# A change to a kernel

A Trainium2 kernel in Tile for eight cores. Each change is traced through the code before it is run; then its result is given, and at the end why.

## The inputs

From the reference program:

~~~python
kernel_name = 'mk_prb_d1_jaxref_r2_d10c29'
_drawn_inputs = setup_float32
def setup_float32(seed: int=0):
    np.random.seed(seed)
    _w = jnp.asarray
    def _L0_attn_setup():
        import jax, jax.numpy as jnp
        import numpy as np
        B, S, D, H = (4, 1024, 512, 16)
        HD = D // H
        key = jax.random.key(0)
        ks = jax.random.split(key, 5)
        s = 1.0 / np.sqrt(D)
        return {'x': jax.random.normal(ks[0], (B, S, D), dtype=jnp.float32), 'W_attn': jax.random.normal(ks[1], (D, 3 * D), dtype=jnp.float32) * s, 'b_attn': jnp.zeros((3 * D,), dtype=jnp.float32), 'W_proj': jax.random.normal(ks[2], (D, D), dtype=jnp.float32) * s, 'b_proj': jnp.zeros((D,), dtype=jnp.float32)}
    _L0_attn_in = _L0_attn_setup()
    def _L0_ffn_setup():
        import jax, jax.numpy as jnp
        import numpy as np
        BLOCK = 16
        _GRID = jnp.array([0.0, 0.5, 1.0, 1.5, 2.0, 3.0, 4.0, 6.0], dtype=jnp.float32)
        _MID = jnp.array([0.25, 0.75, 1.25, 1.75, 2.5, 3.5, 5.0], dtype=jnp.float32)
        def fp4_quant_dequant(x):
            shape = x.shape
            xb = x.reshape(shape[:-1] + (shape[-1] // BLOCK, BLOCK))
            scale = jnp.max(jnp.abs(xb), axis=-1, keepdims=True) / 6.0
            scale = jnp.maximum(scale, jnp.float32(1e-12))
            xn = xb / scale
            idx = jnp.searchsorted(_MID, jnp.abs(xn))
            q = _GRID[idx] * jnp.sign(xn) * scale
            return q.reshape(shape)
        def fp4_linear(x, w):
            xq = fp4_quant_dequant(x)
            wq = fp4_quant_dequant(w)
            return jnp.einsum('bsk,nk->bsn', xq, wq)
        key = jax.random.key(0)
        k1, k2, k3, k4 = jax.random.split(key, 4)
        H, I = (512, 1408)
        x = jax.random.normal(k1, (4, 2048, H), dtype=jnp.float32)
        w_gate = jax.random.normal(k2, (I, H), dtype=jnp.float32) * 0.02
        w_up = jax.random.normal(k3, (I, H), dtype=jnp.float32) * 0.02
        w_down = jax.random.normal(k4, (H, I), dtype=jnp.float32) * 0.02
        return {'x': x, 'w_gate': w_gate, 'w_up': w_up, 'w_down': w_down}
    _L0_ffn_in = _L0_ffn_setup()
    _d = {'L0_attn_x': _L0_attn_in['x'], 'L0_attn_W_attn': _L0_attn_in['W_attn'], 'L0_attn_b_attn': _L0_attn_in['b_attn'], 'L0_attn_W_proj': _L0_attn_in['W_proj'], 'L0_attn_b_proj': _L0_attn_in['b_proj'], 'L0_ffn_w_gate': _L0_ffn_in['w_gate'], 'L0_ffn_w_up': _L0_ffn_in['w_up'], 'L0_ffn_w_down': _L0_ffn_in['w_down']}
    _x0 = _d['L0_attn_x']
    _d['L0_attn_x'] = jax.random.normal(jax.random.fold_in(jax.random.key(0), 1), (8, 1024, 512), dtype=_x0.dtype)
    del _x0
    return _d
def setup_float32(seed=0):
    import zlib
    import numpy as np
    out = dict(_drawn_inputs(seed))
    spreads = {'L0_attn_b_attn': (0.0, 0.1), 'L0_attn_b_proj': (0.0, 0.1)}
    factors = {}
    for name, (base, spread) in spreads.items():
        noise = np.random.default_rng([zlib.crc32(name.encode()), seed]).standard_normal(out[name].shape)
        drawn = base * np.exp(spread * noise) if base else spread * noise
        out[name] = jnp.asarray(drawn.astype(out[name].dtype))
    for name, factor in factors.items():
        out[name] = (out[name] * factor).astype(out[name].dtype)
    return out
def setup_inputs():
    return {k: jnp.asarray(v).astype(jnp.bfloat16) for k, v in setup_float32(0).items()}
~~~

## The kernel

This version passes the check below.

~~~python
from contextlib import ExitStack
import concourse.bass as bass
from concourse import mybir
from concourse.masks import make_identity
BF = mybir.dt.bfloat16
F = mybir.dt.float32
I16 = mybir.dt.int16
I32 = mybir.dt.int32
A = mybir.AluOpType
ACT = mybir.ActivationFunctionType
X = mybir.AxisListType.X
S, D, H, HD, I = 1024, 512, 16, 32, 1408
NT = S // 128
SCALE = HD ** -0.5
SAFE = 110000.0
RG = [list(range(8))]
def input_shard_spec():
    mesh = ("core_a", "core_b", "hbm")
    return {
        "L0_attn_x": (mesh, None, None),
        "L0_ffn_w_gate": (mesh, None),
        "L0_ffn_w_up": (mesh, None),
        "L0_ffn_w_down": (mesh, None),
    }
def quant_chain(nc, pool, src, dst, G, B, tag, floor=1e-12, off=False):
    N = G * 16 * B
    def v4(t, n=16):
        return t[:, : G * n * B].rearrange("p (g e b) -> p g e b", g=G, b=B)
    t0 = pool.tile([128, N], BF, name=f"q0{tag}")
    t1 = pool.tile([128, N], BF, name=f"q1{tag}")
    t2 = pool.tile([128, N], BF, name=f"q2{tag}")
    mm = pool.tile([128, N // 2], BF, name=f"q3{tag}")
    sc = pool.tile([128, G * B], BF, name=f"q4{tag}")
    rf = pool.tile([128, G * B], BF, name=f"q5{tag}")
    a = v4(t0)
    nc.vector.tensor_scalar(t0[:].bitcast(I16), src.bitcast(I16), 0x7FFF, None, op0=A.bitwise_and)
    yield
    m = v4(mm, 8)
    nc.vector.tensor_tensor(m, a[:, :, 0:8, :], a[:, :, 8:16, :], op=A.max)
    yield
    nc.vector.tensor_tensor(m[:, :, 0:4, :], m[:, :, 0:4, :], m[:, :, 4:8, :], op=A.max)
    nc.vector.tensor_tensor(m[:, :, 0:2, :], m[:, :, 0:2, :], m[:, :, 2:4, :], op=A.max)
    yield
    nc.vector.tensor_tensor(m[:, :, 0:1, :], m[:, :, 0:1, :], m[:, :, 1:2, :], op=A.max)
    s3 = sc[:].rearrange("p (g b) -> p g b", g=G)
    nc.vector.tensor_scalar(s3, m[:, :, 0, :], 1.0 / 6.0, floor, op0=A.mult, op1=A.max)
    with nc.allow_low_precision(reason="block scale reciprocal, rounded to bf16"):
        nc.vector.reciprocal(rf[:], sc[:])
    yield
    sb = s3[:, :, None, :].to_broadcast([128, G, 16, B])
    rb = rf[:].rearrange("p (g b) -> p g b", g=G)[:, :, None, :].to_broadcast([128, G, 16, B])
    srcv = src.rearrange("p (g e b) -> p g e b", g=G, b=B)
    nc.vector.tensor_tensor(v4(t1), srcv, rb, op=A.mult)
    yield
    nc.vector.tensor_scalar(t0[:].bitcast(I16), t1[:].bitcast(I16), 0x7F80, None, op0=A.bitwise_and)
    nc.vector.tensor_scalar(t0[:], t0[:], 1.0, 96.0, op0=A.max, op1=A.mult)
    yield
    nc.vector.tensor_tensor(t2[:], t1[:], t0[:], op=A.add)
    yield
    nc.vector.tensor_tensor(t2[:], t2[:], t0[:], op=A.subtract)
    yield
    eng = nc.gpsimd if off else nc.vector
    eng.tensor_tensor(dst.rearrange("p (g e b) -> p g e b", g=G, b=B), v4(t2), sb, op=A.mult)
    yield
def drain(gen):
    for _ in gen:
        pass
def kernel(tc, ins, outs):
    body(tc, ins, outs, force_slow=False)
def body(tc, ins, outs, force_slow):
    nc = tc.nc
    out = outs[0]
    x = ins["L0_attn_x"]
    es = ExitStack()
    with es:
        sb = es.enter_context(tc.sbuf_pool(name="sb", bufs=1))
        wallg = sb.tile([128, 8, 1408], BF, name="wallg")
        walld = sb.tile([128, 8, 704], BF, name="walld")
        xt = sb.tile([128, NT, 512], BF, name="xt")
        wpt = sb.tile([128, 4, 512], BF, name="wpt")
        xqT = sb.tile([128, 4, S], BF, name="xqT")
        qk = sb.tile([128, 8, S], BF, name="qk")
        vv = sb.tile([128, NT, H, 33], BF, name="vv")
        xc = sb.tile([128, NT, 512], F, name="xc")
        xn = sb.tile([128, NT, 512], BF, name="xn")
        sendg = sb.tile([128, 1408], BF, name="sendg")
        sendd = sb.tile([128, 704], BF, name="sendd")
        cb = sb.tile([128, 512], F, name="cb")
        flag = sb.tile([1, 1], I32, name="flag")
        ident = sb.tile([128, 128], BF, name="ident")
        dags = [nc.dram_tensor(f"ag{t}", [8, 128, 512], BF) for t in range(NT)]
        cc = es.enter_context(
            tc.collective(replica_groups=RG, shared_outs=[wallg[:], walld[:]] + [d[:] for d in dags], sems=NT + 2)
        )
        def tp(pool, dst, src, t0, t1, eng):
            for t in range(t0, t1, 2):
                pt = pool.tile([128, 4, 256], BF, name="pt")
                for u in range(2):
                    for kc in range(4):
                        nc.tensor.transpose(
                            pt[:, kc, 128 * u : 128 * u + 128], src[:, t + u, 128 * kc : 128 * kc + 128], ident[:]
                        )
                if eng is nc.scalar:
                    nc.scalar.copy(dst[:, :, 128 * t : 128 * t + 256], pt[:])
                else:
                    nc.vector.tensor_copy(dst[:, :, 128 * t : 128 * t + 256], pt[:])
        with tc.sbuf_pool(name="pa", bufs=1) as pa, tc.psum_pool(name="ppa", bufs=3) as ppa:
            gu = pa.tile([128, 3, 512], BF, name="gu")
            wd = pa.tile([128, 704], BF, name="wd")
            wat = pa.tile([128, 4, 1536], BF, name="wat")
            brow = pa.tile([12, 128], BF, name="brow")
            bprow = pa.tile([1, 512], BF, name="bprow")
            nc.gpsimd.memset(gu[64:128, 2, :], 0.0)
            xr = x[:, :, :].rearrange("o (t p) d -> p (o t) d", p=128)
            wg, wu = ins["L0_ffn_w_gate"], ins["L0_ffn_w_up"]
            wdn = ins["L0_ffn_w_down"]
            nc.sync.dma_start(out=xt[:, 0:2, :], in_=xr[:, 0:2, :])
            nc.scalar.dma_start(out=xt[:, 2:4, :], in_=xr[:, 2:4, :])
            nc.sync.dma_start(out=gu[:, 0, :], in_=wg[0:128, :])
            nc.scalar.dma_start(out=gu[48:128, 1, :], in_=wu[0:80, :])
            nc.sync.dma_start(out=gu[0:48, 1, :], in_=wg[128:176, :])
            nc.scalar.dma_start(out=gu[0:96, 2, :], in_=wu[80:176, :])
            nc.sync.dma_start(out=xt[:, 4:8, :], in_=xr[:, 4:8, :])
            nc.sync.dma_start(out=wd[0:64, :], in_=wdn[:, 0:704])
            nc.sync.dma_start(out=wd[64:128, :], in_=wdn[:, 704:1408])
            wsrc = ins["L0_attn_W_attn"][:, :].rearrange("(b kc el) n -> el b kc n", kc=4, el=4)
            for el in range(4):
                nc.sync.dma_start(out=wat[32 * el : 32 * el + 32, :, :], in_=wsrc[el])
            nc.sync.dma_start(out=brow[:], in_=ins["L0_attn_b_attn"][:].rearrange("(c p) -> c p", p=128))
            nc.sync.dma_start(out=bprow[:], in_=ins["L0_attn_b_proj"][:].rearrange("(o n) -> o n", o=1))
            nc.sync.dma_start(out=wpt[:], in_=ins["L0_attn_W_proj"][:, :].rearrange("(k p) n -> p k n", p=128))
            make_identity(nc, ident[:])
            mhalf = pa.tile([128, NT], F, name="mhalf")
            nc.gpsimd.memset(mhalf[:], -0.5)
            ones = pa.tile([1, 128], BF, name="ones")
            nc.gpsimd.memset(ones[:], 1.0)
            blk = pa.tile([128, 4], BF, name="blk")
            nc.gpsimd.memset(blk[:], 0.0)
            for h in range(4):
                nc.gpsimd.memset(blk[32 * h : 32 * h + 32, h : h + 1], 1.0)
            st = pa.tile([128, NT, 6], F, name="st")
            ag = pa.tile([128, NT, 2], F, name="ag")
            rs = pa.tile([128, NT], F, name="rs")
            nb = pa.tile([128, NT], F, name="nb")
            xnT = pa.tile([128, 4, S], BF, name="xnT")
            def stats(t0, t1):
                for t in range(t0, t1):
                    nc.vector.bn_stats(st[:, t, :], xt[:, t, :])
                    nc.vector.bn_aggr(ag[:, t, :], st[:, t, :])
                nc.vector.tensor_scalar(rs[:, t0:t1], ag[:, t0:t1, 1], 1e-5, None, op0=A.add)
                nc.gpsimd.tensor_tensor(rs[:, t0:t1], rs[:, t0:t1], mhalf[:, t0:t1], op=A.pow)
                nc.vector.scalar_tensor_tensor(
                    nb[:, t0:t1], ag[:, t0:t1, 0], -1.0, rs[:, t0:t1], op0=A.mult, op1=A.mult
                )
            def apply(t, eng):
                o = xn[:, t, :].rearrange("p (e b) -> p b e", e=16)
                i = xt[:, t, :].rearrange("p (b e) -> p b e", e=16)
                if eng is nc.scalar:
                    nc.scalar.activation(o, i, ACT.Identity, scale=rs[:, t : t + 1], bias=nb[:, t : t + 1])
                else:
                    nc.vector.tensor_scalar(o, i, rs[:, t : t + 1], nb[:, t : t + 1], op0=A.mult, op1=A.add)
            bps = ppa.tile([128, 12], BF, name="pt")
            nc.tensor.transpose(bps[:], brow[:], ident[0:12, 0:12])
            bcol = pa.tile([128, 8], F, name="bcol")
            bvb = pa.tile([128, 4, 128], BF, name="bvb")
            wp = pa.tile([128, 2240], BF, name="wp")
            wq = pa.tile([128, 2240], BF, name="wq")
            stats(0, 4)
            for t in range(4):
                apply(t, nc.vector if t % 2 else nc.scalar)
            tp(ppa, xnT, xn, 0, 2, nc.scalar)
            tp(ppa, xnT, xn, 2, 4, nc.vector)
            nc.vector.tensor_copy(bcol[:], bps[:, 0:8])
            for k in range(3):
                nc.scalar.copy(
                    wp[:, 512 * k : 512 * k + 512].rearrange("p (e b) -> p b e", e=16),
                    gu[:, k, :].rearrange("p (b e) -> p b e", e=16),
                )
            nq = ppa.tile([128, 256], F, name="nq", bufs=1)
            sqs = [pa.tile([128, S], BF, name=f"sq{c}") for c in range(8)]
            def qk_chunk(c, hf):
                ps = ppa.tile([128, 512], F, name="mm")
                for kc in range(4):
                    nc.tensor.matmul(
                        ps[:],
                        wat[:, kc, 128 * c : 128 * c + 128],
                        xnT[:, kc, 512 * hf : 512 * hf + 512],
                        start=kc == 0,
                        stop=kc == 3,
                    )
                cs = slice(512 * hf, 512 * hf + 512)
                nc.scalar.activation(qk[:, c, cs], ps[:], ACT.Identity, bias=bcol[:, c : c + 1])
                nc.gpsimd.tensor_tensor(sqs[c][:, cs], qk[:, c, cs], qk[:, c, cs], op=A.mult)
            def norms(c, hf):
                for t in range(4 * hf, 4 * hf + 4):
                    j = 32 * c + 4 * t
                    nc.tensor.matmul(
                        nq[:, j : j + 4],
                        sqs[c][:, 128 * t : 128 * t + 128],
                        blk[:],
                        start=(c == 0 and t == 0),
                        stop=True,
                        skip_group_check=True,
                    )
            def v_tile(t):
                ps = ppa.tile([128, 512], F, name="mm")
                for kc in range(4):
                    nc.tensor.matmul(
                        ps[:],
                        xnT[:, kc, 128 * t : 128 * t + 128],
                        wat[:, kc, 1024:1536],
                        start=kc == 0,
                        stop=kc == 3,
                    )
                nc.scalar.copy(vv[:, t, :, 0:32], ps[:].rearrange("p (h d) -> p h d", d=32))
                nc.gpsimd.memset(vv[:, t, :, 32:33], 1.0)
            stats(4, 8)
            for c in range(4):
                qk_chunk(c, 0)
            for t in range(4, 8):
                apply(t, nc.vector)
            for c in range(4, 8):
                qk_chunk(c, 0)
            tp(ppa, xnT, xn, 4, 8, nc.vector)
            drain(quant_chain(nc, pa, wp[:, 0:1536], wq[:, 0:1536], 3, 32, "w"))
            nc.scalar.copy(
                wp[:, 1536:2240].rearrange("p (e b) -> p b e", e=16),
                wd[:].rearrange("p (b e) -> p b e", e=16),
            )
            for c in range(0, 4):
                qk_chunk(c, 1)
                norms(c, 0)
            for kp in range(2):
                pt = ppa.tile([128, 1024], BF, name="pt")
                for kk in range(2):
                    kc = 2 * kp + kk
                    for k in range(3):
                        n = 128 if k < 2 else 96
                        nc.tensor.transpose(
                            pt[:, 352 * kk + 128 * k : 352 * kk + 128 * k + n],
                            wq[0:n, 512 * k + 128 * kc : 512 * k + 128 * kc + 128],
                            ident[0:n, 0:n],
                        )
                nc.vector.tensor_copy(
                    sendg[:, 704 * kp : 704 * kp + 704].rearrange("p (k e b) -> p k e b", k=4, b=11),
                    pt[:, 0:704].rearrange("p (k b e) -> p k e b", k=4, b=11),
                )
            inc = cc.remote_dma_broadcast_einops(
                wallg[:], sendg[:], remote_sem=cc.sems[NT], repeat="R p f -> S p R f"
            )
            cc.wait_inc(cc.sems[NT], inc, acquire=[wallg[:]])
            for c in range(4, 8):
                qk_chunk(c, 1)
                norms(c, 0)
            drain(quant_chain(nc, pa, wp[:, 1536:2240], wq[:, 1536:2240], 1, 44, "d"))
            for t in range(4):
                v_tile(t)
                norms(2 * t, 1)
                norms(2 * t + 1, 1)
            pt = ppa.tile([128, 1024], BF, name="pt")
            dq = wq[:, 1536:2240]
            for c in range(5):
                nc.tensor.transpose(pt[:, 64 * c : 64 * c + 64], dq[0:64, 128 * c : 128 * c + 128], ident[0:64, 0:64])
            nc.tensor.transpose(pt[0:64, 320:384], dq[0:64, 640:704], ident[0:64, 0:64])
            pt2 = ppa.tile([128, 1024], BF, name="pt")
            nc.tensor.transpose(pt2[64:128, 0:64], dq[64:128, 0:64], ident[64:128, 64:128])
            for c in range(5):
                o = 64 + 128 * c
                nc.tensor.transpose(
                    pt2[:, 64 * c + 64 : 64 * c + 128], dq[64:128, o : o + 128], ident[64:128, 64:128]
                )
            for dst, src in (
                (sendd[:, 0:320], pt[:, 0:320]),
                (sendd[0:64, 320:384], pt[0:64, 320:384]),
                (sendd[64:128, 320:384], pt2[64:128, 0:64]),
                (sendd[:, 384:704], pt2[:, 64:384]),
            ):
                nc.vector.tensor_scalar(dst, src, 0.5, None, op0=A.mult)
            inc = cc.remote_dma_broadcast_einops(
                walld[:], sendd[:], remote_sem=cc.sems[NT + 1], repeat="R p f -> S p R f"
            )
            cc.wait_inc(cc.sems[NT + 1], inc, acquire=[walld[:]])
            xq = pa.tile([128, 4, 512], BF, name="xq")
            qx = quant_chain(
                nc, pa, xn[:, 0:4, :].rearrange("p t d -> p (t d)"), xq[:].rearrange("p t d -> p (t d)"), 4, 32, "x"
            )
            next(qx)
            nc.vector.tensor_copy(bvb[:], bps[:, 8:12, None].to_broadcast([128, 4, 128]))
            for t in range(4, 8):
                v_tile(t)
            m2 = pa.tile([128, 2], BF, name="m2")
            nc.vector.tensor_reduce(m2[:], nq[:].rearrange("p (a n) -> p a n", a=2), axis=X, op=A.max)
            mt = ppa.tile([1, 256], F, name="mm")
            nc.tensor.matmul(mt[:, 0:128], m2[:, 0:1], ident[:], start=True, stop=True)
            nc.tensor.matmul(mt[:, 128:256], m2[:, 1:2], ident[:], start=False, stop=True, skip_group_check=True)
            mx = pa.tile([1, 2], F, name="mx")
            nc.vector.tensor_reduce(mx[:], mt[:].rearrange("p (a n) -> p a n", a=2), axis=X, op=A.max)
            pr = pa.tile([1, 1], F, name="pr")
            nc.vector.tensor_tensor(pr[:], mx[:, 0:1], mx[:, 1:2], op=A.mult)
            nc.vector.tensor_scalar(flag[:], pr[:], -1.0 if force_slow else SAFE, None, op0=A.is_le)
            cbp = ppa.tile([128, 512], F, name="mm")
            for c in range(4):
                nc.tensor.matmul(cbp[:], bvb[:, c, :], wpt[:, c, :], start=c == 0, stop=False)
            nc.tensor.matmul(cbp[:], ones[:], bprow[:], start=False, stop=True)
            nc.vector.tensor_copy(cb[:], cbp[:])
            for t in range(NT):
                nc.gpsimd.tensor_tensor(xc[:, t, :], xt[:, t, :], cb[:], op=A.add)
            drain(qx)
            tp(ppa, xqT, xq, 0, 2, nc.scalar)
            tp(ppa, xqT, xq, 2, 4, nc.scalar)
        safe = nc.values_load(flag[0:1, 0:1], min_val=0, max_val=1)
        with tc.If(safe == 0):
            with tc.sbuf_pool(name="psl", bufs=2) as sl, tc.psum_pool(name="pps", bufs=1) as pps:
                for qt in range(NT):
                    ys = sl.tile([128, 512], BF, name="ys")
                    K = 128 * (qt + 1)
                    for h in range(H):
                        c, r = h // 4, 32 * (h % 4)
                        sp = pps.tile([128, 1024], F, name="sp")
                        for k0 in range(0, K, 512):
                            k1 = min(K, k0 + 512)
                            nc.tensor.matmul(
                                sp[:, k0:k1],
                                qk[r : r + 32, c, 128 * qt : 128 * qt + 128],
                                qk[r : r + 32, 4 + c, k0:k1],
                                start=True,
                                stop=True,
                            )
                        ss = sl.tile([128, 1024], F, name="ss")
                        nc.vector.tensor_copy(ss[:, 0:K], sp[:, 0:K])
                        nc.gpsimd.affine_select(
                            ss[:, K - 128 : K], ss[:, K - 128 : K], pattern=[[-1, 128]], compare_op=A.is_ge,
                            fill=-1e38, base=0, channel_multiplier=1,
                        )
                        nm = sl.tile([128, 1], F, name="nm")
                        nc.vector.tensor_reduce(nm[:], ss[:, 0:K], axis=X, op=A.max)
                        nc.vector.tensor_scalar(nm[:], nm[:], -SCALE, None, op0=A.mult)
                        pb = sl.tile([128, 1024], BF, name="pb")
                        ls = sl.tile([128, 1], F, name="ls")
                        nc.scalar.activation(
                            pb[:, 0:K], ss[:, 0:K], ACT.Exp, bias=nm[:], scale=SCALE, accum_out=ls[:]
                        )
                        ptp = pps.tile([128, 1024], BF, name="ptp")
                        for k in range(qt + 1):
                            nc.tensor.transpose(
                                ptp[:, 128 * k : 128 * k + 128], pb[:, 128 * k : 128 * k + 128], ident[:]
                            )
                        pts = sl.tile([128, 1024], BF, name="pts")
                        nc.vector.tensor_copy(pts[:, 0:K], ptp[:, 0:K])
                        yp = pps.tile([128, 32], F, name="yp")
                        for k in range(qt + 1):
                            nc.tensor.matmul(
                                yp[:], pts[:, 128 * k : 128 * k + 128], vv[:, k, h, 0:32], start=k == 0, stop=k == qt
                            )
                        nc.vector.reciprocal(ls[:], ls[:])
                        nc.vector.tensor_scalar(ys[:, 32 * h : 32 * h + 32], yp[:], ls[:], None, op0=A.mult)
                    ytp = pps.tile([128, 512], BF, name="ytp")
                    for kc in range(4):
                        nc.tensor.transpose(
                            ytp[:, 128 * kc : 128 * kc + 128], ys[:, 128 * kc : 128 * kc + 128], ident[:]
                        )
                    yts = sl.tile([128, 512], BF, name="yts")
                    nc.vector.tensor_copy(yts[:], ytp[:])
                    op = pps.tile([128, 512], F, name="op")
                    for kc in range(4):
                        nc.tensor.matmul(
                            op[:], yts[:, 128 * kc : 128 * kc + 128], wpt[:, kc, :], start=kc == 0, stop=kc == 3
                        )
                    nc.vector.tensor_tensor(xc[:, qt, :], xc[:, qt, :], op[:], op=A.add)
                nc.vector.memset(qk[:, 0:4, :], 0.0)
                nc.vector.memset(vv[:, :, :, 0:32], 0.0)
        pb2 = es.enter_context(tc.sbuf_pool(name="pb2", bufs=2))
        pp = es.enter_context(tc.psum_pool(name="pp", bufs=1))
        pid = nc.sync.partition_id()
        ys = {}
        hTs = {}
        hbs = {}
        y_ready = set()
        def attention(tiles):
            t0, nt = tiles[0], len(tiles)
            q0, W = 128 * t0, 128 * nt
            nk = t0 + nt
            ya = pb2.tile([128, nt, 512], BF, name=f"ya{t0}", bufs=1)
            for j, t in enumerate(tiles):
                ys[t] = ya[:, j, :]
            steps = [(c, k) for c in range(4) for k in range(nk)]
            live = {}
            av = None
            LAG = 2
            for i in range(len(steps) + LAG):
                if i < len(steps):
                    c, k = steps[i]
                    lo = max(0, 128 * k - q0)
                    sp = pp.tile([128, 4, 512], F, name="sp")
                    for u in range(4):
                        nc.tensor.matmul(
                            sp[:, u, lo:W],
                            qk[32 * u : 32 * u + 32, 4 + c, 128 * k : 128 * k + 128],
                            qk[32 * u : 32 * u + 32, c, q0 + lo : q0 + W],
                            start=True,
                            stop=True,
                        )
                    pe = pb2.tile([128, 4, 384], BF, name="pe", bufs=4)
                    for u in (0, 2):
                        nc.scalar.activation(
                            pe[:, u : u + 2, lo:W], sp[:, u : u + 2, lo:W], ACT.Exp, scale=SCALE
                        )
                    if 128 * k >= q0:
                        nc.gpsimd.affine_select(
                            pe[:, :, lo : lo + 128], pe[:, :, lo : lo + 128], pattern=[[0, 4], [1, 128]],
                            compare_op=A.is_ge, fill=0.0, base=0, channel_multiplier=-1,
                        )
                    live[i] = pe
                if i >= LAG:
                    c, k = steps[i - LAG]
                    pe = live.pop(i - LAG)
                    if k == 0:
                        av = pp.tile([128, 3, 4, 33], F, name="av")
                    for j in range(max(0, k - t0), nt):
                        for u in range(4):
                            nc.tensor.matmul(
                                av[:, j, u, :],
                                pe[:, u, 128 * j : 128 * j + 128],
                                vv[:, k, 4 * c + u, :],
                                start=(k == 0 and j == 0 and u == 0),
                                stop=True,
                                skip_group_check=True,
                            )
                    if k == nk - 1:
                        rl = pb2.tile([128, 3, 4], F, name="rl")
                        nc.vector.reciprocal(rl[:, 0:nt, :], av[:, 0:nt, :, 32])
                        nc.vector.tensor_tensor(
                            ya[:, :, 128 * c : 128 * c + 128].rearrange("p t (u d) -> p t u d", u=4),
                            av[:, 0:nt, :, 0:32],
                            rl[:, 0:nt, :, None].to_broadcast([128, nt, 4, 32]),
                            op=A.mult,
                        )
                        if c == 3:
                            y_ready.update(tiles)
                yield
        def gate_up(t):
            hb = pb2.tile([128, 1408], BF, name="hb")
            hbs[t] = hb
            hv = hb[:].rearrange("p (f e b) -> p f e b", f=2, e=16)
            for g in range(4):
                gp = pp.tile([128, 352], F, name="gp")
                up = pp.tile([128, 352], F, name="up")
                for dst, o in ((gp, 0), (up, 176)):
                    for kc in range(4):
                        nc.tensor.matmul(
                            dst[:].rearrange("p (r n) -> p r n", r=2),
                            xqT[:, kc, 128 * t : 128 * t + 128],
                            wallg[:, 2 * g : 2 * g + 2, 352 * kc + o : 352 * kc + o + 176],
                            start=kc == 0,
                            stop=kc == 3,
                        )
                    if o == 0:
                        th = pb2.tile([128, 352], BF, name="th")
                        nc.scalar.activation(th[:], gp[:], ACT.Tanh, scale=0.5)
                        h1 = pb2.tile([128, 352], BF, name="h1")
                        nc.vector.scalar_tensor_tensor(h1[:], th[:], 1.0, gp[:], op0=A.add, op1=A.mult)
                        yield
                bo = 22 * (g % 2)
                nc.vector.tensor_tensor(
                    hv[:, g // 2, :, bo : bo + 22].rearrange("p e (r b) -> p e r b", r=2),
                    h1[:].rearrange("p (r e b) -> p e r b", r=2, e=16),
                    up[:].rearrange("p (r e b) -> p e r b", r=2, e=16),
                    op=A.mult,
                )
                yield
        def down(t, po, last):
            for c in range(11):
                nc.tensor.matmul(
                    po[:].rearrange("p (r n) -> p r n", r=8),
                    hTs[t][:, c, :],
                    walld[:, :, 64 * c : 64 * c + 64],
                    start=c == 0,
                    stop=last and c == 10,
                )
                if c % 3 == 2:
                    yield
        def send_out(t, po):
            ot = pb2.tile([128, 512], BF, name="ot", bufs=4)
            nc.vector.tensor_tensor(ot[:], po[:], xc[:, t, :], op=A.add)
            d = dags[t]
            sem = cc.sems[t]
            inc = cc.remote_dma_broadcast_einops(d[:], ot[:], remote_sem=sem, repeat="R p f -> S R p f")
            cc.wait_inc(sem, inc, acquire=[d[:]])
            with tc.If(pid == 0):
                nc.sync.dma_start(out=out[:, 128 * t : 128 * t + 128, :], in_=d[:])
        def y_transposed(t):
            pt = pp.tile([128, 4, 128], BF, name="ms")
            for kc in range(4):
                nc.tensor.transpose(pt[:, kc, :], ys[t][:, 128 * kc : 128 * kc + 128], ident[:])
            yT = pb2.tile([128, 4, 128], BF, name="yT")
            nc.vector.tensor_copy(yT[:], pt[:])
            return yT
        def project(po, yT, first):
            for kc in range(4):
                nc.tensor.matmul(po[:], yT[:, kc, :], wpt[:, kc, :], start=first and kc == 0, stop=kc == 3)
        early = []
        def ffn_rest(t):
            hq = pb2.tile([128, 1408], BF, name="hq")
            yield from quant_chain(nc, pb2, hbs[t][:], hq[:], 2, 44, "h", floor=2e-12)
            hT = pb2.tile([128, 11, 128], BF, name="hT")
            for c0, c1 in ((0, 6), (6, 11)):
                pt = pp.tile([128, 6, 128], BF, name="ms")
                for c in range(c0, c1):
                    nc.tensor.transpose(pt[:, c - c0, :], hq[:, 128 * c : 128 * c + 128], ident[:])
                nc.vector.tensor_copy(hT[:, c0:c1, :], pt[:, 0 : c1 - c0, :])
                yield
            hTs[t] = hT
            combined = t >= 4
            while combined and t not in y_ready:
                yield "blocked"
            if combined:
                yT = y_transposed(t)
                yield
            po = pp.tile([128, 512], F, name="ms")
            yield from down(t, po, not combined)
            if combined:
                project(po, yT, False)
                yield
                send_out(t, po)
            else:
                nc.vector.tensor_tensor(xc[:, t, :], xc[:, t, :], po[:], op=A.add)
                early.append(t)
            yield
        def second_half():
            xq = pb2.tile([128, 4, 512], BF, name="xq2", bufs=1)
            yield from quant_chain(
                nc, pb2, xn[:, 4:8, :].rearrange("p t d -> p (t d)"), xq[:].rearrange("p t d -> p (t d)"), 4, 32, "y"
            )
            for t in range(4, 8, 2):
                pt = pp.tile([128, 4, 256], BF, name="ms")
                for u in range(2):
                    for kc in range(4):
                        nc.tensor.transpose(
                            pt[:, kc, 128 * u : 128 * u + 128], xq[:, t - 4 + u, 128 * kc : 128 * kc + 128], ident[:]
                        )
                nc.vector.tensor_copy(xqT[:, :, 128 * t : 128 * t + 256], pt[:])
                yield
        def finish(t):
            yT = y_transposed(t)
            yield
            po = pp.tile([128, 512], F, name="ms")
            project(po, yT, True)
            yield
            send_out(t, po)
            yield
        def chain(*gens):
            for g in gens:
                yield from g()
        order = [0, 1, 2, 3, 5, 6, 7, 4]
        fa = chain(*[(lambda t=t: gate_up(t)) for t in order])
        fb = chain(
            lambda: ffn_rest(0),
            second_half,
            *[(lambda t=t: ffn_rest(t)) for t in order[1:]],
            lambda: finish(2),
            lambda: finish(3),
        )
        att = chain(lambda: attention([5, 6, 7]), lambda: attention([2, 3, 4]), lambda: attention([0, 1]))
        n_att = 34 + 22 + 10
        n_fa = 64
        n_fb = 4 * 16 + 4 * 17 + 12 + 6
        lead = 9
        da = db = 0
        for i in range(n_att):
            next(att, None)
            a_goal = min(n_fa, lead + (n_fa * (i + 1)) // (n_att - 14))
            while da < a_goal:
                next(fa, None)
                da += 1
            b_goal = min(n_fb, (n_fb * max(0, i - 2)) // (n_att - 6))
            while db < b_goal:
                r = next(fb, "end")
                if r in ("end", "blocked"):
                    break
                db += 1
        drain(fa)
        drain(fb)
        drain(finish(0))
        drain(finish(1))
~~~

## The check

Each version is built for the chip and then run in the instruction-level simulator with its race detector on. The run must end, and the outputs must be finite and agree with the reference within bounds. A version can fail by a data race, a semaphore race, a deadlock, NaN or inf, wrong values, a read of memory that it has not written, or a refusal by the build. The simulator fills memory that was never written with NaN and refuses most reads of bytes that still belong to an earlier tile. Tile gives a tile its slot at its first write; tiles of one tag take their slots in the order in which the code first writes them, while other ready work may be reordered; a deadlock over slots is found when the kernel is built.

## Change 1, to the kernel above

~~~diff
--- before.py
+++ after.py
@@ -104,31 +104,46 @@
                     nc.scalar.copy(dst[:, :, 128 * t : 128 * t + 256], pt[:])
                 else:
                     nc.vector.tensor_copy(dst[:, :, 128 * t : 128 * t + 256], pt[:])
-        with tc.sbuf_pool(name="pa", bufs=1) as pa, tc.psum_pool(name="ppa", bufs=3) as ppa:
+        with (
+            tc.manual_schedule(
+                engines={
+                    mybir.EngineType.PE,
+                    mybir.EngineType.Activation,
+                    mybir.EngineType.DVE,
+                    mybir.EngineType.Pool,
+                    mybir.EngineType.SP,
+                }
+            ),
+            tc.sbuf_pool(name="pa", bufs=1) as pa,
+            tc.psum_pool(name="ppa", bufs=3) as ppa,
+        ):
             gu = pa.tile([128, 3, 512], BF, name="gu")
             wd = pa.tile([128, 704], BF, name="wd")
             wat = pa.tile([128, 4, 1536], BF, name="wat")
             brow = pa.tile([12, 128], BF, name="brow")
             bprow = pa.tile([1, 512], BF, name="bprow")
-            nc.gpsimd.memset(gu[64:128, 2, :], 0.0)
+            nc.vector.memset(gu[64:128, 2, :], 0.0)
             xr = x[:, :, :].rearrange("o (t p) d -> p (o t) d", p=128)
             wg, wu = ins["L0_ffn_w_gate"], ins["L0_ffn_w_up"]
             wdn = ins["L0_ffn_w_down"]
+            wsrc = ins["L0_attn_W_attn"][:, :].rearrange("(b kc el) n -> el b kc n", kc=4, el=4)
             nc.sync.dma_start(out=xt[:, 0:2, :], in_=xr[:, 0:2, :])
             nc.scalar.dma_start(out=xt[:, 2:4, :], in_=xr[:, 2:4, :])
+            for el in range(4):
+                eng = nc.scalar if el == 1 else nc.sync
+                eng.dma_start(out=wat[32 * el : 32 * el + 32, :, 0:1024], in_=wsrc[el][:, :, 0:1024])
+            nc.sync.dma_start(out=brow[:], in_=ins["L0_attn_b_attn"][:].rearrange("(c p) -> c p", p=128))
+            nc.sync.dma_start(out=xt[:, 4:8, :], in_=xr[:, 4:8, :])
             nc.sync.dma_start(out=gu[:, 0, :], in_=wg[0:128, :])
-            nc.scalar.dma_start(out=gu[48:128, 1, :], in_=wu[0:80, :])
+            nc.sync.dma_start(out=gu[48:128, 1, :], in_=wu[0:80, :])
             nc.sync.dma_start(out=gu[0:48, 1, :], in_=wg[128:176, :])
-            nc.scalar.dma_start(out=gu[0:96, 2, :], in_=wu[80:176, :])
-            nc.sync.dma_start(out=xt[:, 4:8, :], in_=xr[:, 4:8, :])
+            nc.sync.dma_start(out=gu[0:96, 2, :], in_=wu[80:176, :])
+            for el in range(4):
+                nc.sync.dma_start(out=wat[32 * el : 32 * el + 32, :, 1024:1536], in_=wsrc[el][:, :, 1024:1536])
             nc.sync.dma_start(out=wd[0:64, :], in_=wdn[:, 0:704])
             nc.sync.dma_start(out=wd[64:128, :], in_=wdn[:, 704:1408])
-            wsrc = ins["L0_attn_W_attn"][:, :].rearrange("(b kc el) n -> el b kc n", kc=4, el=4)
-            for el in range(4):
-                nc.sync.dma_start(out=wat[32 * el : 32 * el + 32, :, :], in_=wsrc[el])
-            nc.sync.dma_start(out=brow[:], in_=ins["L0_attn_b_attn"][:].rearrange("(c p) -> c p", p=128))
+            nc.sync.dma_start(out=wpt[:], in_=ins["L0_attn_W_proj"][:, :].rearrange("(k p) n -> p k n", p=128))
             nc.sync.dma_start(out=bprow[:], in_=ins["L0_attn_b_proj"][:].rearrange("(o n) -> o n", o=1))
-            nc.sync.dma_start(out=wpt[:], in_=ins["L0_attn_W_proj"][:, :].rearrange("(k p) n -> p k n", p=128))
             make_identity(nc, ident[:])
             mhalf = pa.tile([128, NT], F, name="mhalf")
             nc.gpsimd.memset(mhalf[:], -0.5)
@@ -138,6 +153,9 @@
             nc.gpsimd.memset(blk[:], 0.0)
             for h in range(4):
                 nc.gpsimd.memset(blk[32 * h : 32 * h + 32, h : h + 1], 1.0)
+            nc.gpsimd.memset(vv[:, :, :, 32:33], 1.0)
+            warm = pa.tile([128, 512], BF, name="warm")
+            nc.vector.memset(warm[:], 0.0)
             st = pa.tile([128, NT, 6], F, name="st")
             ag = pa.tile([128, NT, 2], F, name="ag")
             rs = pa.tile([128, NT], F, name="rs")
@@ -149,6 +167,7 @@
                     nc.vector.bn_aggr(ag[:, t, :], st[:, t, :])
                 nc.vector.tensor_scalar(rs[:, t0:t1], ag[:, t0:t1, 1], 1e-5, None, op0=A.add)
                 nc.gpsimd.tensor_tensor(rs[:, t0:t1], rs[:, t0:t1], mhalf[:, t0:t1], op=A.pow)
+            def offset(t0, t1):
                 nc.vector.scalar_tensor_tensor(
                     nb[:, t0:t1], ag[:, t0:t1, 0], -1.0, rs[:, t0:t1], op0=A.mult, op1=A.mult
                 )
@@ -159,23 +178,13 @@
                     nc.scalar.activation(o, i, ACT.Identity, scale=rs[:, t : t + 1], bias=nb[:, t : t + 1])
                 else:
                     nc.vector.tensor_scalar(o, i, rs[:, t : t + 1], nb[:, t : t + 1], op0=A.mult, op1=A.add)
-            bps = ppa.tile([128, 12], BF, name="pt")
-            nc.tensor.transpose(bps[:], brow[:], ident[0:12, 0:12])
             bcol = pa.tile([128, 8], F, name="bcol")
             bvb = pa.tile([128, 4, 128], BF, name="bvb")
             wp = pa.tile([128, 2240], BF, name="wp")
             wq = pa.tile([128, 2240], BF, name="wq")
-            stats(0, 4)
-            for t in range(4):
-                apply(t, nc.vector if t % 2 else nc.scalar)
-            tp(ppa, xnT, xn, 0, 2, nc.scalar)
-            tp(ppa, xnT, xn, 2, 4, nc.vector)
-            nc.vector.tensor_copy(bcol[:], bps[:, 0:8])
-            for k in range(3):
-                nc.scalar.copy(
-                    wp[:, 512 * k : 512 * k + 512].rearrange("p (e b) -> p b e", e=16),
-                    gu[:, k, :].rearrange("p (b e) -> p b e", e=16),
-                )
+            for _ in range(10):
+                ps = ppa.tile([128, 512], F, name="mm")
+                nc.tensor.matmul(ps[:], warm[:, 0:128], warm[:], start=True, stop=True)
             nq = ppa.tile([128, 256], F, name="nq", bufs=1)
             sqs = [pa.tile([128, S], BF, name=f"sq{c}") for c in range(8)]
             def qk_chunk(c, hf):
@@ -213,21 +222,51 @@
                         stop=kc == 3,
                     )
                 nc.scalar.copy(vv[:, t, :, 0:32], ps[:].rearrange("p (h d) -> p h d", d=32))
-                nc.gpsimd.memset(vv[:, t, :, 32:33], 1.0)
+            def wcopy(k):
+                nc.scalar.copy(
+                    wp[:, 512 * k : 512 * k + 512].rearrange("p (e b) -> p b e", e=16),
+                    gu[:, k, :].rearrange("p (b e) -> p b e", e=16),
+                )
+            def steps(gen, n):
+                for _ in range(n):
+                    next(gen, None)
+            stats(0, 4)
+            offset(0, 4)
+            for t in range(4):
+                apply(t, nc.vector if t % 2 else nc.scalar)
+            tp(ppa, xnT, xn, 0, 2, nc.scalar)
+            tp(ppa, xnT, xn, 2, 4, nc.vector)
+            bps = ppa.tile([128, 12], BF, name="bps", bufs=1)
+            nc.tensor.transpose(bps[:], brow[:], ident[0:12, 0:12])
+            nc.vector.tensor_copy(bcol[:], bps[:, 0:8])
+            nc.vector.tensor_copy(bvb[:], bps[:, 8:12, None].to_broadcast([128, 4, 128]))
+            for c in range(3):
+                qk_chunk(c, 0)
             stats(4, 8)
-            for c in range(4):
-                qk_chunk(c, 0)
+            qk_chunk(3, 0)
+            wcopy(0)
+            qk_chunk(4, 0)
+            wcopy(1)
+            wcopy(2)
+            offset(4, 8)
             for t in range(4, 8):
                 apply(t, nc.vector)
-            for c in range(4, 8):
-                qk_chunk(c, 0)
-            tp(ppa, xnT, xn, 4, 8, nc.vector)
-            drain(quant_chain(nc, pa, wp[:, 0:1536], wq[:, 0:1536], 3, 32, "w"))
+            qk_chunk(5, 0)
+            qw = quant_chain(nc, pa, wp[:, 0:1536], wq[:, 0:1536], 3, 32, "w")
+            qd = quant_chain(nc, pa, wp[:, 1536:2240], wq[:, 1536:2240], 1, 44, "d")
+            steps(qw, 2)
+            qk_chunk(6, 0)
+            tp(ppa, xnT, xn, 4, 6, nc.scalar)
+            qk_chunk(7, 0)
+            tp(ppa, xnT, xn, 6, 8, nc.vector)
+            drain(qw)
+            qk_chunk(0, 1)
+            norms(0, 0)
             nc.scalar.copy(
                 wp[:, 1536:2240].rearrange("p (e b) -> p b e", e=16),
                 wd[:].rearrange("p (b e) -> p b e", e=16),
             )
-            for c in range(0, 4):
+            for c in range(1, 6):
                 qk_chunk(c, 1)
                 norms(c, 0)
             for kp in range(2):
@@ -245,18 +284,32 @@
                     sendg[:, 704 * kp : 704 * kp + 704].rearrange("p (k e b) -> p k e b", k=4, b=11),
                     pt[:, 0:704].rearrange("p (k b e) -> p k e b", k=4, b=11),
                 )
+            qk_chunk(6, 1)
+            norms(6, 0)
             inc = cc.remote_dma_broadcast_einops(
                 wallg[:], sendg[:], remote_sem=cc.sems[NT], repeat="R p f -> S p R f"
             )
             cc.wait_inc(cc.sems[NT], inc, acquire=[wallg[:]])
-            for c in range(4, 8):
-                qk_chunk(c, 1)
-                norms(c, 0)
-            drain(quant_chain(nc, pa, wp[:, 1536:2240], wq[:, 1536:2240], 1, 44, "d"))
-            for t in range(4):
+            qk_chunk(7, 1)
+            norms(7, 0)
+            steps(qd, 5)
+            for t in range(3):
                 v_tile(t)
-                norms(2 * t, 1)
-                norms(2 * t + 1, 1)
+                for c in range(3 * t, min(8, 3 * t + 3)):
+                    norms(c, 1)
+            m2 = pa.tile([128, 2], BF, name="m2")
+            nc.vector.tensor_reduce(m2[:], nq[:].rearrange("p (a n) -> p a n", a=2), axis=X, op=A.max)
+            mt = ppa.tile([1, 256], F, name="mm")
+            nc.tensor.matmul(mt[:, 0:128], m2[:, 0:1], ident[:], start=True, stop=True)
+            nc.tensor.matmul(mt[:, 128:256], m2[:, 1:2], ident[:], start=False, stop=True, skip_group_check=True)
+            mx = pa.tile([1, 2], F, name="mx")
+            nc.vector.tensor_reduce(mx[:], mt[:].rearrange("p (a n) -> p a n", a=2), axis=X, op=A.max)
+            pr = pa.tile([1, 1], F, name="pr")
+            nc.vector.tensor_tensor(pr[:], mx[:, 0:1], mx[:, 1:2], op=A.mult)
+            nc.vector.tensor_scalar(flag[:], pr[:], -1.0 if force_slow else SAFE, None, op0=A.is_le)
+            v_tile(3)
+            drain(qd)
+            v_tile(4)
             pt = ppa.tile([128, 1024], BF, name="pt")
             dq = wq[:, 1536:2240]
             for c in range(5):
@@ -280,34 +333,23 @@
                 walld[:], sendd[:], remote_sem=cc.sems[NT + 1], repeat="R p f -> S p R f"
             )
             cc.wait_inc(cc.sems[NT + 1], inc, acquire=[walld[:]])
-            xq = pa.tile([128, 4, 512], BF, name="xq")
-            qx = quant_chain(
-                nc, pa, xn[:, 0:4, :].rearrange("p t d -> p (t d)"), xq[:].rearrange("p t d -> p (t d)"), 4, 32, "x"
-            )
-            next(qx)
-            nc.vector.tensor_copy(bvb[:], bps[:, 8:12, None].to_broadcast([128, 4, 128]))
-            for t in range(4, 8):
-                v_tile(t)
-            m2 = pa.tile([128, 2], BF, name="m2")
-            nc.vector.tensor_reduce(m2[:], nq[:].rearrange("p (a n) -> p a n", a=2), axis=X, op=A.max)
-            mt = ppa.tile([1, 256], F, name="mm")
-            nc.tensor.matmul(mt[:, 0:128], m2[:, 0:1], ident[:], start=True, stop=True)
-            nc.tensor.matmul(mt[:, 128:256], m2[:, 1:2], ident[:], start=False, stop=True, skip_group_check=True)
-            mx = pa.tile([1, 2], F, name="mx")
-            nc.vector.tensor_reduce(mx[:], mt[:].rearrange("p (a n) -> p a n", a=2), axis=X, op=A.max)
-            pr = pa.tile([1, 1], F, name="pr")
-            nc.vector.tensor_tensor(pr[:], mx[:, 0:1], mx[:, 1:2], op=A.mult)
-            nc.vector.tensor_scalar(flag[:], pr[:], -1.0 if force_slow else SAFE, None, op0=A.is_le)
             cbp = ppa.tile([128, 512], F, name="mm")
             for c in range(4):
                 nc.tensor.matmul(cbp[:], bvb[:, c, :], wpt[:, c, :], start=c == 0, stop=False)
             nc.tensor.matmul(cbp[:], ones[:], bprow[:], start=False, stop=True)
+            xq = pa.tile([128, 2, 512], BF, name="xq")
+            drain(
+                quant_chain(
+                    nc, pa, xn[:, 0:2, :].rearrange("p t d -> p (t d)"), xq[:].rearrange("p t d -> p (t d)"),
+                    2, 32, "x",
+                )
+            )
             nc.vector.tensor_copy(cb[:], cbp[:])
-            for t in range(NT):
-                nc.gpsimd.tensor_tensor(xc[:, t, :], xt[:, t, :], cb[:], op=A.add)
-            drain(qx)
+            for t in range(5, 8):
+                v_tile(t)
             tp(ppa, xqT, xq, 0, 2, nc.scalar)
-            tp(ppa, xqT, xq, 2, 4, nc.scalar)
+        for t in range(NT):
+            nc.gpsimd.tensor_tensor(xc[:, t, :], xt[:, t, :], cb[:], op=A.add)
         safe = nc.values_load(flag[0:1, 0:1], min_val=0, max_val=1)
         with tc.If(safe == 0):
             with tc.sbuf_pool(name="psl", bufs=2) as sl, tc.psum_pool(name="pps", bufs=1) as pps:
@@ -526,20 +568,20 @@
                 nc.vector.tensor_tensor(xc[:, t, :], xc[:, t, :], po[:], op=A.add)
                 early.append(t)
             yield
-        def second_half():
-            xq = pb2.tile([128, 4, 512], BF, name="xq2", bufs=1)
+        def quant_x(t):
+            xq = pb2.tile([128, 2, 512], BF, name="xq2")
             yield from quant_chain(
-                nc, pb2, xn[:, 4:8, :].rearrange("p t d -> p (t d)"), xq[:].rearrange("p t d -> p (t d)"), 4, 32, "y"
+                nc, pb2, xn[:, t : t + 2, :].rearrange("p t d -> p (t d)"), xq[:].rearrange("p t d -> p (t d)"),
+                2, 32, "y",
             )
-            for t in range(4, 8, 2):
-                pt = pp.tile([128, 4, 256], BF, name="ms")
-                for u in range(2):
-                    for kc in range(4):
-                        nc.tensor.transpose(
-                            pt[:, kc, 128 * u : 128 * u + 128], xq[:, t - 4 + u, 128 * kc : 128 * kc + 128], ident[:]
-                        )
-                nc.vector.tensor_copy(xqT[:, :, 128 * t : 128 * t + 256], pt[:])
-                yield
+            pt = pp.tile([128, 4, 256], BF, name="ms")
+            for u in range(2):
+                for kc in range(4):
+                    nc.tensor.transpose(
+                        pt[:, kc, 128 * u : 128 * u + 128], xq[:, u, 128 * kc : 128 * kc + 128], ident[:]
+                    )
+            nc.vector.tensor_copy(xqT[:, :, 128 * t : 128 * t + 256], pt[:])
+            yield
         def finish(t):
             yT = y_transposed(t)
             yield
@@ -555,15 +597,19 @@
         fa = chain(*[(lambda t=t: gate_up(t)) for t in order])
         fb = chain(
             lambda: ffn_rest(0),
-            second_half,
-            *[(lambda t=t: ffn_rest(t)) for t in order[1:]],
+            lambda: quant_x(2),
+            lambda: ffn_rest(1),
+            lambda: ffn_rest(2),
+            lambda: quant_x(4),
+            lambda: quant_x(6),
+            *[(lambda t=t: ffn_rest(t)) for t in order[3:]],
             lambda: finish(2),
             lambda: finish(3),
         )
         att = chain(lambda: attention([5, 6, 7]), lambda: attention([2, 3, 4]), lambda: attention([0, 1]))
         n_att = 34 + 22 + 10
         n_fa = 64
-        n_fb = 4 * 16 + 4 * 17 + 12 + 6
+        n_fb = 4 * 16 + 4 * 17 + 33 + 6
         lead = 9
         da = db = 0
         for i in range(n_att):
~~~

### Trace

1. The diff in order.
 - A `tc.manual_schedule` over five engines wraps the `pa`/`ppa` scope.
 - The `gu` memset moves to `nc.vector`. Loads are reordered, and `wat` is loaded in column pieces 0:1024 and 1024:1536.
 - One memset sets all of `vv[:, :, :, 32:33]`, replacing the memset in `v_tile`. New tile `warm`, 10 dummy matmuls into tag `mm`.
 - `offset` is split out of `stats`. `bps` moves to its own tag with `bufs=1`, and `bvb` is copied early.
 - `wcopy` and `steps` are added. `qk_chunk`, `norms`, `v_tile`, `qw`, `qd` and the flag chain are reordered.
 - `xq` shrinks to `[128, 2, 512]`, and the last `tp` into `xqT` covers only t = 0..1. The `xc` adds move after the scope.
 - `second_half` becomes `quant_x(t)` for t = 2, 4, 6, run inside `fb`. `n_fb` becomes 171.

2. Loads and memsets. `gu[64:128, 2, :]` is zeroed before the DMA into `gu[0:96, 2, :]`. They overlap on 64..95, in code order on one tile, so Tile adds the wait. Rows 96..127 stay zero and rows 0..95 come from `wu[80:176]`. The `wat` pieces cover 0..1535 for all four `el`. Closed.

3. PSUM in `ppa`: `pt` 3, `mm` 3, `nq` 1, `bps` 1 make 8 banks of 2 KiB, exactly the 8 banks the Trainium skill's PSUM page gives. `pt` at 1024 bf16 is 2048 bytes and `mm` at 512 fp32 is 2048 bytes. It fits. In SBUF, `warm` adds 1024 bytes, while `xq` halves and the `x` temporaries fall from N = 2048 to 1024; the `y` temporaries halve too. No growth.

4. Warm-up: `warm` is written by `nc.vector.memset` before `nc.tensor.matmul(ps[:], warm[:, 0:128], warm[:], start=True, stop=True)`. Ten tiles rotate through three `mm` slots, each used by PE alone, so each is released by an earlier PE instruction. No cycle.

5. Is `nb` ready for `apply`? `offset(0, 4)` follows `stats(0, 4)`, and `offset(4, 8)` stands before `for t in range(4, 8): apply(t, nc.vector)`. `rs` comes from gpsimd, a tracked dependency. `bcol` and `bvb` are copied from `bps` after its transpose, before `qk_chunk(0, 0)`. Closed.

6. Does `nq` get fully written with one clearing start? `norms(0, 0)` comes first, after `qk_chunk(0, 1)`; at c = 0, t = 0 it carries `start=True`, which clears the bits of the bank. Then `norms(c, 0)` runs for c = 1..5, 6, 7. In the `v_tile` loop t = 0 gives c 0..2, t = 1 gives 3..5, t = 2 gives 6..7 for `norms(c, 1)`. Columns reach 32·7 + 4·7 + 3 = 255, all written before the `m2` reduce. Squares for both halves exist by then. Closed.

7. Can the in-order schedule stall on slots? In `mm`, `mt` is read by the `mx` reduce before `v_tile(3)`, and `cbp` is copied to `cb` before `v_tile(5)`. `pt` and `pt2` live together in three slots. Each reuse waits only on instructions printed earlier, so the printed order itself is a valid order. The lines behind `cc.wait_inc` are not printed. `qd` is lazy: its first step runs after the scalar copy into `wp[:, 1536:2240]`. Closed as far as printed.

8. Who now writes `xqT`? The scope writes it only by `tp(ppa, xqT, xq, 0, 2, nc.scalar)`: the t loop takes one trip, columns 0..255. The line for tiles 2..3 is gone. Columns 256..511 are now written only by `quant_x(2)`, 512..767 by `quant_x(4)`, 768..1023 by `quant_x(6)`, all in `fb`. The reader is `gate_up(t)` in `fa`, through `xqT[:, kc, 128 * t : 128 * t + 128]`. Question: does the code trace each writer before its reader? Dependencies follow traced order, so a read traced first has no writer to wait for.

9. `fa` counts. `gate_up` yields twice per g, 8 per tile. Calls 1..16 are tiles 0 and 1; call 17 enters `gate_up(2)` and issues its `gp` matmuls on columns 256..383.
 `a_goal = min(64, 9 + (64*(i+1))//52)`. At i = 0 it is 10. At i = 5 it is 9 + 384//52 = 16. At i = 6 it is 9 + 448//52 = 17. So `gate_up(2)` is traced at i = 6.

10. `fb` counts. `quant_chain` has 9 yields. `ffn_rest(0)` is 9 + 2 + 3 (c = 2, 5, 8) + 1 = 15. `quant_x(2)` follows: 9 calls for its chain, and its tenth issues the transposes and the copy to `xqT`, so the write is call 25.
 `b_goal = (171*max(0, i-2))//60`. At i = 5 it is 8; at i = 6, 11; at i = 10, 22; at i = 11, 25. Within a trip `fa` also runs ahead of `fb`. When `gate_up(2)` is traced, `fb` has made 8 calls and is still inside `ffn_rest(0)`'s chain. The copy comes five trips later.

11. Could anything else fill columns 256..511 first? A search of the printed code finds only `tp` and `quant_x` writing `xqT`. The `If(safe == 0)` block writes `xc`, `qk` and `vv`, not `xqT`. `xqT` sits in pool `sb` with `bufs=1` and its own name, opened before `pa`, so no earlier tile's data lies there. The matmul of `gate_up(2)` therefore reads bytes never written. The later copy is ordered after that read as a write after read; it does not help.

12. The same fault recurs further on. `gate_up(5)` is call 33 of `fa`, at i = 19 (9 + 1280//52 = 33). `quant_x(4)` writes at call 15 + 10 + 15 + 15 + 10 = 65 of `fb`, but by i = 18 `b_goal` is 171·16//60 = 45. In the old code `second_half` ended at call 26, with 40 made by i = 18, so its order held. The lead of 9 suits four ready tiles, not two.

13. Weighing. Orders in `ppa`, banks and the `nq` group close. The read of `xqT[:, kc, 256:384]` before any write is certain, because Python trace order fixes it. No race is involved, as Tile sees one tile and orders the late write behind the read. The simulator's fill makes those bytes NaN, so NaN would be the visible consequence; the event met first is the read of memory never written. The forecast is failure by that read, with NaN in the gate products as the nearest alternative name.

Verdict before the run: it reads memory that it has not written, or goes out of bounds (chance of passing: 3 in 100).

### Result

The version read memory that it had not written, or went out of bounds.

~~~text
concourse.bass_interp.WorkerFailure: Worker process crashed during simulation: 2 (exit code 1), 3 (exit code 1), 4 (exit code 1), 5 (exit code 1), 6 (exit code 1), 7 (exit code 1), 8 (exit code 1)
Worker 2 raised RuntimeError: Attempt to read data for sbuf tensor xqT_101 (id: 10) accessed memory that's uninitialized
(The other workers' errors are in this exception's `raised`, and on stderr.)
~~~

## Trying a fix

Steps 8 to 11 found it: xqT_101 in the message is `xqT`, which `gate_up(2)` reads at columns 256..383 before call 25 of `fb` is traced; step 12 gives the same slip for tile 5. Each tile's writer must be traced first, so the interleaving loop now pulls it.

~~~diff
--- before.py
+++ after.py
@@ -419,4 +419,5 @@
         hbs = {}
         y_ready = set()
+        x_ready = {0, 1}
         def attention(tiles):
             t0, nt = tiles[0], len(tiles)
@@ -582,4 +583,5 @@
                     )
             nc.vector.tensor_copy(xqT[:, :, 128 * t : 128 * t + 256], pt[:])
+            x_ready.update((t, t + 1))
             yield
         def finish(t):
@@ -617,4 +619,7 @@
             a_goal = min(n_fa, lead + (n_fa * (i + 1)) // (n_att - 14))
             while da < a_goal:
+                while order[da // 8] not in x_ready:
+                    next(fb)
+                    db += 1
                 next(fa, None)
                 da += 1
~~~

At `da` 16, 32 and 40 the loop pulls `fb` to calls 25, 65 and 75, so every copy into `xqT` precedes its reader. The calls pulled include `ffn_rest(0)`, then `ffn_rest(1)` and `ffn_rest(2)`, whose `hb` tiles are already traced, and none can block on `y_ready`. `da` stays below 64, so the index holds. The remaining risk is a second fault in the reordered first scope, or a slot cycle from the new interleaving; both look small. Chance of passing: 88 in 100.

The patched version passed the check.

The passing run confirms that writer-first tracing of `xqT` removes the unwritten read; the patched version was not run on a chip. It cures the fault. It gives up even pacing of `fb`: bursts of 17, 20 and 10 calls come at i = 6, 19 and 25, taking along the rest of `ffn_rest(0)` in the first and of `ffn_rest(2)` in the second. `ffn_rest(1)` is not among the calls pulled, contrary to the text before the run: its calls 26 to 40 are made by the ordinary pacing. `finish(2)` and `finish(3)` read `ys` without a check of `y_ready` of their own, but `ffn_rest(4)` stands before them in `fb` and blocks until tile 4 is in `y_ready`, and `attention([2, 3, 4])` adds tiles 2, 3 and 4 together.

## Why change 1 failed

The deciding rule: a read depends only on writes traced earlier, and the generator loop sets that order, so a later copy is a write after that read. In the passing kernel `tp` of tiles 2..3 protected tiles 2 and 3, and `second_half` wrote the rest by call 26, ahead of `gate_up(5)`. A chip would be harmed (not run): tile 2's gate products, and its up products for g = 0 to 2, would use whatever bytes lay there.

The trace in hindsight. The forecast was right. Steps 8 to 10 decided it, and their counts recount correctly. Step 12's second place also holds: `gate_up(5)` is call 33, at i = 19, against `quant_x(4)` at call 65 with 45 made. The patched version keeps those call numbers and makes `fb` catch up before the reader is traced. Step 7 left the lines behind `cc.wait_inc` aside; the verdict did not rest on them. The first result names the tensor but no instruction.

To carry over. When a change moves the producer of a buffer into one of two interleaved Python generators, count the calls of both up to the first read and the write, since a read traced before its write is not made to wait for it.
